# A change to a kernel

A Trainium2 kernel in raw Bass. Each change is traced through the code before it is run; then its result is given, and at the end why.

## The inputs

From the reference program:

~~~python
kernel_name = 'mk_gnn_preln_d2_gnn_r8_5cfd81'
~~~

The reference program's inputs, by name, type and shape:

~~~text
x: float32 [6250, 128]
src: int32 [206250]
dst: int32 [206250]
edge_attr_128: float32 [206250, 128]
edge_weight: float32 [206250]
L0_gnn_kernel: float32 [128, 128]
L0_gnn_bias: float32 [128]
L1_gnn_W_fwd: float32 [256, 128]
L1_gnn_b_fwd: float32 [128]
L1_gnn_W_back: float32 [256, 128]
L1_gnn_b_back: float32 [128]
L1_gnn_gamma: float32 [128]
L1_gnn_beta: float32 [128]
~~~

## The kernel

This version passes the check below. Parts that the changes do not touch are left out, as marked.

~~~python
from contextlib import ExitStack
import numpy as np
import concourse.bass as bass
from concourse import mybir
F32 = mybir.dt.float32
BF16 = mybir.dt.bfloat16
I32 = mybir.dt.int32
ALU = mybir.AluOpType
ACT = mybir.ActivationFunctionType
AX_X = mybir.AxisListType.X
N = 6250
E = 206250
F = 128
P = 128
NP, NT = 125, 50
J = 8
GE = P * J
NG = 2 * -(-E // (2 * GE))
EP = NG * GE
FULL = E // GE
TAILP, TAILJ = divmod(E - FULL * GE, J)
PADKEY = N
SPARE = N + 1
ROWS = 6400
REC = 4
K = 8
LN_EPS = 1e-5
# ... lines 28 to 30 left out
SLOTS = 64
STEP = 4
NEAR = E // STEP + 1
TILES = ROWS // P
HI = -(-N // P)
SUPER = TILES // 2
PAIRS = P
HH = 2 * HI
ROUND = 12582912.0
def semaphores(nc, ctx, prefix):
    taken = []
    def sem(name):
        taken.append(nc.alloc_semaphore(prefix + name))
        return taken[-1]
    def clear():
        nc.clear_and_free_semaphores(taken)
        nc.all_engine_barrier()
    ctx.callback(clear)
    return sem
class Net:
    pass
def setup_and_degrees(nc, d):
    with ExitStack() as ctx:
        sb = lambda name, shape, dt=F32: ctx.enter_context(nc.sbuf_tensor(name, shape, dt))
        sem = semaphores(nc, ctx, "setup_")
# ... lines 56 to 75 left out
        stat = sb("stat", [NP, 3, NT])
        src_f, dst_f, rel_f, w = (rec[:, :, r, :] for r in range(REC))
        hist, hist_dst, spread = d.bank[0:3]
        edges_in = sem("edges_in")
        x_in = sem("x_in")
        zeroed = sem("zeroed")
# ... lines 82 to 84 left out
        done = sem("done")
# ... lines 86 to 90 left out
        var_ready = sem("var_ready")
        std_ready = sem("std_ready")
# ... lines 93 to 95 left out
        sums_ready, mean_ready, scale_ready, normed = sem("sums_ready"), sem("mean_ready"), sem("scale_ready"), sem("normed")
        hot_used = sem("hot_used")
        step = sem("step")
        stored = sem("stored")
        cleared = sem("cleared")
        block = ctx.enter_context(nc.Block())
        @block.sync
        def _(sp):
            sp.dma_start(x[:], d.x.rearrange("(p t) f -> p t f", p=NP)).then_inc(x_in, 16)
            sp.wait_ge(pads, 3)
            for a, t in ((d.src, src_i[:]), (d.dst, dst_i[:]), (d.w, w)):
                sp.dma_start(t[:, 0:FULL, :], a[0:FULL * GE].rearrange("(g p j) -> p g j", p=P, j=J)).then_inc(edges_in, 16)
                at = FULL * GE
                sp.dma_start(t[0:TAILP, FULL, :], a[at:at + TAILP * J].rearrange("(p j) -> p j", j=J)).then_inc(edges_in, 16)
                sp.dma_start(t[TAILP:TAILP + 1, FULL, 0:TAILJ], a[at + TAILP * J:E].rearrange("(p j) -> p j", p=1)).then_inc(edges_in, 16)
            sp.wait_ge(rec_ready, 1)
            linear = lambda a: a.rearrange("(g p j) -> p g j", p=P, j=J)
            for a, t in ((d.src_i, src_i[:]), (d.dst_i, dst_i[:]), (d.src_f, src_f), (d.dst_f, dst_f), (d.rel_f, rel_f)):
                sp.dma_start(linear(a), t).then_inc(stored, 16)
            sp.dma_start(d.rec.rearrange("g p r -> p g r"), rec[:].rearrange("p g r j -> p g (r j)")).then_inc(stored, 16)
            sp.wait_ge(stored, 16 * 6)
            sp.dma_start(d.near, bass.AP(d.src_f.tensor, 0, [[STEP, NEAR], [1, SLOTS]])).then_inc(stored, 16)
            sp.wait_ge(zeroed, 1)
# ... lines 119 to 123 left out
            for t in (d.g, d.h1):
                sp.dma_start(t[N:ROWS, :].rearrange("(p r) f -> p (r f)", r=2), zeros[0:(ROWS - N) // 2, 0:2 * F]).then_inc(cleared, 16)
            sp.wait_ge(g_ready, 1)
            sp.dma_start(d.g[0:N, :].rearrange("(p t) f -> p t f", p=NP), xc[:]).then_inc(stored, 16)
            sp.wait_ge(stored, 16 * 8)
            sp.wait_ge(cleared, 16 * (5 * len(d.cleared) + 2))
        @block.gpsimd
        def _(pool):
            nc.gpsimd.memset(d.ident[:], 0.0).then_inc(ident_ready, 1)
            nc.gpsimd.memset(d.ones[:], 1.0).then_inc(iota_ready, 1)
            nc.gpsimd.iota(iota_i[:], pattern=[[1, P]], base=0, channel_multiplier=0).then_inc(iota_ready, 1)
            nc.gpsimd.iota(d.part_i[:], pattern=[[0, J]], base=0, channel_multiplier=1).then_inc(iota_ready, 1)
            pool.wait_ge(ident_ready, 1)
            nc.gpsimd.affine_select(out=d.ident[:], in_=d.ident[:], compare_op=ALU.not_equal, fill=1.0, base=0,
                                    pattern=[[-1, P]], channel_multiplier=1).then_inc(ident_ready, 1)
            pool.wait_ge(ident_ready, 2)
            nc.gpsimd.memset(d.attr_sums[:], 0.0).then_inc(ident_ready, 1)
            nc.gpsimd.memset(zeros[:], 0.0).then_inc(zeroed, 1)
        @block.scalar
        def _(act):
            act.wait_ge(x_in, 16)
            for t in range(NT):
                nc.scalar.activation(xc[:, t, :], x[:, t, :], ACT.Copy, accum_out=stat[:, 0, t:t + 1]).then_inc(sums_ready, 1)
            act.wait_ge(mean_ready, 1)
            for t in range(NT):
                nc.scalar.activation(xc[:, t, :], x[:, t, :], ACT.Square, bias=stat[:, 0, t:t + 1], accum_out=stat[:, 1, t:t + 1]).then_inc(sums_ready, 1)
            act.wait_ge(var_ready, 1)
            nc.scalar.activation(stat[:, 2, :], stat[:, 1, :], ACT.Sqrt).then_inc(std_ready, 1)
            act.wait_ge(scale_ready, 1)
            for t in range(NT):
                nc.scalar.activation(xc[:, t, :], x[:, t, :], ACT.Relu, bias=stat[:, 0, t:t + 1], scale=stat[:, 1, t:t + 1]).then_inc(normed, 1)
            act.wait_ge(var_ready, 2)
            nc.scalar.activation(stat[:, 2, :], deg[:], ACT.Sqrt).then_inc(std_ready, 1)
        @block.vector
        def _(dve):
            count = [0]
            def link(ins):
                count[0] += 1
                ins.then_inc(done, 1)
                dve.wait_ge(done, count[0])
# ... lines 164 to 170 stand in the diff
            link(nc.vector.tensor_copy(d.part[:], d.part_i[:]))
            nc.vector.tensor_tensor(d.before_me[:], d.iota[:], d.part[:, 0:1].to_broadcast([P, P]), ALU.is_lt)
            link(nc.vector.tensor_scalar(d.spare[:], d.part[:], float(SPARE), None, ALU.add))
            dve.wait_ge(edges_in, 16 * 9)
            nc.vector.tensor_copy(src_f, src_i[:])
            nc.vector.tensor_copy(dst_f, dst_i[:]).then_inc(dst_ready, 1)
            dve.wait_ge(dst_ready, 1)
            for m, node in enumerate((src_f, dst_f)):
                link(nc.vector.tensor_scalar(row_f[:], node, 1.0 / NT, 0.5 / NT - 0.5, ALU.mult, ALU.add))
                link(nc.vector.tensor_scalar(row_f[:], row_f[:], ROUND, ROUND, ALU.add, ALU.subtract))
                nc.vector.tensor_copy(row_of[:, m, :, :], row_f[:])
                link(nc.vector.scalar_tensor_tensor(col_of[:, m, :, :], row_f[:], -float(NT), node, ALU.mult, ALU.add))
            link(nc.vector.tensor_copy(w_parts[:, 0, :, :], w))
            link(nc.vector.tensor_tensor(row_f[:], w, w_parts[:, 0, :, :], ALU.subtract))
            link(nc.vector.tensor_copy(w_parts[:, 1, :, :], row_f[:]))
            link(nc.vector.tensor_tensor(w_parts[:, 2, :, :], row_f[:], w_parts[:, 1, :, :], ALU.subtract))
            link(nc.vector.tensor_copy(numbers[:], d.iota[:].unsqueeze(2).to_broadcast([P, P, WJ])))
# ... lines 188 to 190 left out
            nc.vector.tensor_tensor(rel_f, dst_f, base_b[:].unsqueeze(2).to_broadcast([P, NG, J]), ALU.subtract).then_inc(rec_ready, 1)
# ... lines 192 to 198 left out
            nc.vector.tensor_scalar(stat[:, 0, :], stat[:, 0, :], -1.0 / F, None, ALU.mult).then_inc(mean_ready, 1)
            dve.wait_ge(sums_ready, 2 * NT)
            nc.vector.tensor_scalar(stat[:, 1, :], stat[:, 1, :], 1.0 / F, LN_EPS, ALU.mult, ALU.add).then_inc(var_ready, 1)
            dve.wait_ge(std_ready, 1)
            link(nc.vector.reciprocal(stat[:, 1, :], stat[:, 2, :]))
            nc.vector.tensor_tensor(stat[:, 0, :], stat[:, 0, :], stat[:, 1, :], ALU.mult).then_inc(scale_ready, 1)
            dve.wait_ge(wide_summed, 1)
            nc.vector.tensor_scalar(d.windowed[:], spread[0:1, 256:257], 0.5, None, ALU.is_lt)
            def one_hots(i, h):
# ... lines 208 to 215 left out
                for part in range(3):
                    last = nc.vector.tensor_tensor(col_w[:, h, part, :, :], col_w[:, h, 3, :, :],
                                                   pair(w_parts[:, part, :, :]).to_broadcast([P, NT, WJ]), ALU.mult)
                last.then_inc(hot_ready, 1)
# ... lines 220 to 241 left out
        def _(pe):
# ... lines 243 to 260 left out
def edge_pass(nc, d, name, rows_from, row_at, key_row, tables, weighted=False, attr=False, window_sums=False):
    width = tables[0].shape[1]
    windowed = row_at is None
    key_lin = (d.src_f, d.dst_f)[key_row]
    with ExitStack() as ctx:
        sb = lambda nm, shape, dt=F32: ctx.enter_context(nc.sbuf_tensor(f"{name}_{nm}", shape, dt))
        sem = semaphores(nc, ctx, name + "_")
# ... lines 268 to 270 left out
        earlier = sb("earlier", [P, J, P])
        before = sb("before", [P, J])
# ... lines 273 to 286 left out
        B = 4
        bank, row_bank, win_bank = d.bank[0:B], d.bank[4:6], d.bank[6:8]
# ... lines 289 to 298 left out
        row_ready = sem("row_ready")
# ... lines 300 to 308 left out
        block = ctx.enter_context(nc.Block())
# ... lines 310 to 320 left out
        def _(sp):
            def half(i, h, first):
# ... lines 323 to 394 left out
        def _(dve):
            def add_window(g, h):
# ... lines 397 to 400 left out
                at = bass.ds(base, P)
                nc.vector.tensor_tensor(d.attr_sums[:, at], d.attr_sums[:, at], win_bank[h][:, 0:P], ALU.add).then_inc(window_added, 1)
            def half(i, h, first):
# ... lines 404 to 440 left out
        def _(pe):
            def half(i, h, first):
# ... lines 443 to 463 left out
                for j in range(J):
# ... lines 465 to 470 left out
                    last = nc.tensor.matmul(bank[j % B][:, 0:F], same[:, h, j, :], pay[:, h, j, :], start=True, stop=True)
                    if attr:
                        last = nc.tensor.matmul(bank[j % B][:, F:2 * F], same[:, h, j, :], attrs[:, h, j, :], start=True, stop=True)
                    last.then_inc(summed, 1)
# ... lines 475 to 479 left out
        def _(act):
            def half(i, h, first):
                g = 2 * i + h
                def make_pay(j):
# ... lines 484 to 489 left out
                    if windowed:
                        act.wait_ge(row_ready, J * g + j + 1)
                        row = row_bank[j % 2][:, 0:F]
                    else:
                        act.wait_ge(rows_in[h][j], 16 * (i + 1))
                        row = rows[:, h, j, :]
                    if weighted:
                        nc.scalar.activation(pay[:, h, j, :], row, ACT.Copy, scale=rec[:, h, 3, j:j + 1]).then_inc(paid, 1)
                    else:
                        nc.scalar.copy(pay[:, h, j, :], row).then_inc(paid, 1)
                make_pay(0)
                for j in range(J):
                    make_pay(j + 1)
                    act.wait_ge(summed, J * g + j + 1)
                    if not first:
                        act.wait_ge(added[j % K], 16 * (per_table * (g - 2) + j // K + 1))
                    nc.scalar.copy(sums[:, h, j, :], bank[j % B][:, 0:width]).then_inc(staged, 1)
            loop(act, half)
def gcn_nodes(nc, d):
# ... lines 509 to 620 stand in the diff
        tile_cnt_b = sb("tile_cnt_b", [TILES, P])
        after_me = sb("after_me", [P, P])
# ... lines 623 to 655 stand in the diff
            pool.sem_inc(turns, 1)
            for t in range(TILES):
                nc.gpsimd.indirect_dma_start(
                    out=near[:, t, :], out_offset=None, in_=d.near,
                    in_offset=bass.IndirectOffsetOnAxis(ap=near_row_i[:, t:t + 1], axis=0)).then_inc(near_in, 16)
        @block.vector
        def _(dve):
            count = [0]
            def link(ins):
# ... lines 665 to 732 stand in the diff
        sem = semaphores(nc, ctx, "ds_")
        QN = WJ
        GOES = PAIRS // QN
        PB = 4
        BATCHES = PAIRS // PB
        PER_GO = QN // PB
        HB = 4
        BLOCKS = -(-HI // HB)
        src_sums = sb("src_sums", [F, TILES * P])
        parts = sb("parts", [P, TILES, 3, F], BF16)
        now = sb("now", [P, 2, 2, 3, F], BF16)
        counts = sb("counts", [P, 2, HI, 2, P], BF16)
        turned = sb("turned", [P, 2, 2, HB * P], BF16)
        lo_hot = sb("lo_hot", [P, 2, P, QN], BF16)
        hi_hot = sb("hi_hot", [P, 2, HH, QN], BF16)
# ... lines 748 to 750 left out
        pair_bank, row_bank, back_bank = d.bank[0:2], d.bank[2:4], d.bank[6:8]
        turn_bank = [b[:].bitcast(BF16) for b in d.bank[4:6]]
        h1_in, ready, done, parts_ready, src_zeroed = sem("h1_in"), sem("ready"), sem("done"), sem("parts_ready"), sem("src_zeroed")
# ... lines 754 to 756 left out
        turn_ready, turn_copied = sem("turn_ready"), sem("turn_copied")
        back_ready, src_added = sem("back_ready"), sem("src_added")
        row_ready, row_copied = sem("row_ready"), sem("row_copied")
        row_stored = [sem(f"row_stored{h}") for h in range(2)]
        now_ready, src_stored, store_turns = sem("now_ready"), sem("src_stored"), sem("store_turns")
        block = ctx.enter_context(nc.Block())
# ... lines 763 to 765 left out
        def loop(eng, pair_of_tiles, peeled=0):
            pair_of_tiles(0, 0, True, False)
            pair_of_tiles(0, 1, True, False)
            last = SUPER // 2 - peeled
# ... lines 770 to 777 left out
        def _(sp):
            sp.dma_start(src_sums[:].rearrange("p (t f) -> p t f", f=F), d.h1.rearrange("(t p) f -> p t f", p=P)).then_inc(h1_in, 16)
            def store(i, h, first, last):
                t = 2 * i + h
                sp.wait_ge(row_copied, t + 1)
                sp.sem_inc(store_turns, 1)
                sp.dma_start(d.row_t[:, bass.ds(t * 2 * P, 2 * P)], row_stage[:, h, :]).then_inc(row_stored[h], 16)
            loop(sp, store)
            sp.wait_ge(src_added, SUPER * BLOCKS)
            sp.dma_start(d.src_t[:, 0:N], src_sums[:, 0:N]).then_inc(src_stored, 16)
            sp.wait_ge(src_stored, 16)
            for h in range(2):
                sp.wait_ge(row_stored[h], 16 * ((SUPER + 1 - h) // 2))
        @block.gpsimd
        def _(pool):
            pool.wait_ge(parts_ready, 1)
            def take(i, h, first, last):
                t = 2 * i + h
                if not first:
                    pool.wait_ge(counts_used, t - 1)
                nc.gpsimd.tensor_copy(now[:, h, :, :, :], parts[:, bass.ds(2 * t, 2), :, :]).then_inc(now_ready, 1)
            loop(pool, take)
        @block.vector
        def _(dve):
            count = [0]
            def link(ins):
                count[0] += 1
                ins.then_inc(done, 1)
                dve.wait_ge(done, count[0])
# ... lines 807 to 816 left out
            h1 = src_sums[:].rearrange("p (t f) -> p t f", f=F)
# ... lines 818 to 827 left out
            def add(i, h, first, last):
                t = 2 * i + h
                for b in range(BLOCKS):
# ... lines 831 to 836 left out
                    here = src_sums[:, b * HB * P:b * HB * P + n]
# ... lines 838 to 843 left out
        def _(pe):
            def pairs(t, h, batch, first=False):
                go, at = divmod(batch, PER_GO)
# ... lines 847 to 850 left out
                for c in range(PB):
                    q = at * PB + c
                    last = nc.tensor.matmul(pair_bank[batch % 2][:, c * HH:(c + 1) * HH], lo_hot[:, go % 2, :, q], hi_hot[:, go % 2, :, q],
# ... lines 854 to 862 left out
            def products(i, h, first, last):
# ... lines 864 to 867 left out
                def turn(b):
                    if b >= BLOCKS:
                        return
                    u, v = BLOCKS * t + b, (BLOCKS * h + b) % 2
                    if not (first and h == 0 and b < 2):
                        pe.wait_ge(turn_copied, u - 1)
                    for half in range(2):
                        for k in range(wide(b)):
                            at = (half * HB + k) * P
                            ins = nc.tensor.transpose(turn_bank[v][:, at:at + P], counts[:, h, b * HB + k, half, :], ident_b[:])
                    ins.then_inc(turn_ready, 1)
                turn(0)
                for b in range(BLOCKS):
                    turn(b + 1)
                    for k in range(wide(b)):
                        tile = b * HB + k
                        for s in range(3):
                            ins = nc.tensor.matmul(row_bank[h][:, 0:2 * P], parts[:, tile, s, :],
# ... lines 886 to 939 left out
def turn_tables(nc, d, name, tables, outs):
    with ExitStack() as ctx:
        sb = lambda nm, shape, dt=F32: ctx.enter_context(nc.sbuf_tensor(f"{name}_{nm}", shape, dt))
        sem = semaphores(nc, ctx, name + "_")
        M = len(outs)
        part = sb("part", [P, K, M * F])
        total = sb("total", [P, M * F])
        stage = sb("stage", [P, M, P])
        loaded, added, turned, folded, stored = sem("loaded"), sem("added"), sem("turned"), sem("folded"), sem("stored")
        store_turns = sem("store_turns")
        turn = d.bank[0:M]
        block = ctx.enter_context(nc.Block())
        @block.sync
        def _(sp):
            def block_of_rows(b):
                at = bass.ds(b * P, P)
                for k in range(K):
                    sp.dma_start(part[:, k, :], tables[k][at, 0:M * F]).then_inc(loaded, 16)
                sp.wait_ge(folded, M * (b + 1))
                sp.sem_inc(store_turns, 1)
                for m, out in enumerate(outs):
                    sp.dma_start(out[:, at], stage[:, m, :]).then_inc(stored, 16)
            block_of_rows(0)
            with sp.Fori(1, ROWS // P) as b:
                block_of_rows(b)
            sp.wait_ge(stored, 16 * M * (ROWS // P))
        @block.vector
        def _(dve):
            with dve.Fori(0, ROWS // P) as b:
                dve.wait_ge(loaded, 16 * K * (b + 1))
                nc.vector.reduce_sum(total[:], part[:].rearrange("p k f -> p f k"), AX_X).then_inc(added, 1)
        @block.tensor
        def _(pe):
            with pe.Fori(0, ROWS // P) as b:
                pe.wait_ge(added, b + 1)
                for m in range(M):
                    last = nc.tensor.transpose(turn[m][:, 0:P], total[:, m * F:(m + 1) * F], d.ident[:])
                last.then_inc(turned, 1)
        @block.scalar
        def _(act):
            def keep(b, first):
                act.wait_ge(turned, b + 1)
                if not first:
                    act.wait_ge(stored, 16 * M * b)
                for m in range(M):
                    nc.scalar.copy(stage[:, m, :], turn[m][:, 0:P]).then_inc(folded, 1)
            keep(0, True)
            with act.Fori(1, ROWS // P) as b:
                keep(b, False)
def relational_sums(nc, d):
    with ExitStack() as ctx:
        sb = lambda nm, shape, dt=F32: ctx.enter_context(nc.sbuf_tensor("n2a_" + nm, shape, dt))
        sem = semaphores(nc, ctx, "n2a_")
        HT = NT // 2
        acc = sb("acc", [NP, 2, HT, F])
        part = sb("part", [NP, 2, HT, F])
# ... lines 996 to 999 left out
        bias = sb("bias", [NP, 2, F])
        scratch = sb("scratch", [NP, 2, F])
        turned, prod = d.bank[0:2], d.bank[2:4]
        w_in, sums_in = sem("w_in"), sem("sums_in")
        acc_in = sem("acc_in")
        part_in = [sem(f"part_in{b}") for b in range(2)]
        part_used = sem("part_used")
        turn_ready, turn_copied = sem("turn_ready"), sem("turn_copied")
        prod_ready, prod_used = sem("prod_ready"), sem("prod_used")
        agg_ready, stored = sem("agg_ready"), sem("stored")
        block = ctx.enter_context(nc.Block())
# ... lines 1011 to 1035 left out
        def _(dve):
# ... lines 1037 to 1044 left out
            for r in range(2):
                if r:
                    dve.wait_ge(stored, 16 * r)
                for tt in range(HT):
# ... lines 1049 to 1053 left out
                    last = nc.vector.scalar_tensor_tensor(agg[:, tt, :], bias[:, 1, :], d.cnt_dst[:, t:t + 1], scratch[:, t % 2, :], ALU.mult, ALU.add)
# ... lines 1055 to 1058 left out
        def _(pe):
            pe.wait_ge(w_in, 16 * 6)
            pe.wait_ge(sums_in, 16 * 3)
            def turn(t):
                r, tt = divmod(t, HT)
                if t >= NT:
                    return
                if tt == 0:
                    pe.wait_ge(part_used, (K - 1) * (r + 1))
                if t >= 2:
                    pe.wait_ge(turn_copied, t - 1)
                nc.tensor.transpose(turned[t % 2][:, 0:NP], acc[:, r, tt, :], d.ident[0:NP, 0:NP]).then_inc(turn_ready, 1)
# ... lines 1071 to 1081 left out
        def _(act):
            for t in range(NT):
                act.wait_ge(turn_ready, t + 1)
                if t >= 2:
                    act.wait_ge(prod_ready, t - 1)
                nc.scalar.copy(turn_sb[:, t % 2, :], turned[t % 2][:, 0:NP]).then_inc(turn_copied, 1)
def last_nodes(nc, d):
    with ExitStack() as ctx:
        sb = lambda name, shape, dt=F32: ctx.enter_context(nc.sbuf_tensor("n2_" + name, shape, dt))
        sem = semaphores(nc, ctx, "n2_")
        agg = sb("agg", [NP, NT, F])
        h1 = sb("h1", [NP, NT, F])
        x1 = sb("x1", [NP, NT, F])
# ... lines 1095 to 1097 left out
        stat = sb("stat", [NP, 3, NT])
        agg_in, loaded, done = sem("agg_in"), sem("loaded"), sem("done")
        var_ready, std_ready = sem("var_ready"), sem("std_ready")
        out_ready, stored = sem("out_ready"), sem("stored")
        block = ctx.enter_context(nc.Block())
        nodes = lambda t: t[0:N, :].rearrange("(p t) f -> p t f", p=NP)
        @block.sync
        def _(sp):
            sp.dma_start(agg[:], nodes(d.agg)).then_inc(agg_in, 16)
            sp.dma_start(h1[:], nodes(d.h1)).then_inc(loaded, 16)
            sp.dma_start(x1[:], nodes(d.x1)).then_inc(loaded, 16)
            for a, t in ((d.gamma, gamma), (d.beta, beta)):
                sp.dma_start(t[:], a.rearrange("(o f) -> o f", o=1).to_broadcast([NP, F])).then_inc(loaded, 16)
            sp.wait_ge(out_ready, 1)
            sp.dma_start(nodes(d.out), work[:]).then_inc(stored, 16)
            sp.wait_ge(stored, 16)
        @block.scalar
        def _(act):
            act.wait_ge(var_ready, 1)
            nc.scalar.activation(stat[:, 2, :], stat[:, 1, :], ACT.Sqrt).then_inc(std_ready, 1)
        @block.vector
        def _(dve):
            count = [0]
            def link(ins):
                count[0] += 1
                ins.then_inc(done, 1)
                dve.wait_ge(done, count[0])
            per_node = lambda r: stat[:, r, :].unsqueeze(2).to_broadcast([NP, NT, F])
# ... lines 1126 to 1138 left out
            nc.vector.tensor_scalar(stat[:, 1, :], stat[:, 1, :], 1.0 / F, LN_EPS, ALU.mult, ALU.add).then_inc(var_ready, 1)
            dve.wait_ge(std_ready, 1)
# ... lines 1141 to 1144 left out
            nc.vector.tensor_tensor(work[:], agg[:], x1[:], ALU.add).then_inc(out_ready, 1)
def program(nc, d):
    dram = lambda name, shape, dt=F32: nc.dram_tensor(name, shape, dt).ap()
    d.src_i, d.dst_i = dram("src_pad", (EP,), I32), dram("dst_pad", (EP,), I32)
    d.src_f, d.dst_f, d.rel_f = dram("src_key", (EP,)), dram("dst_key", (EP,)), dram("dst_offset", (EP,))
    d.rec = dram("edge_records", (NG, P, REC * J))
    d.g, d.h1, d.x1 = dram("g", (ROWS, F)), dram("h1", (ROWS, F)), dram("x1", (ROWS, F))
    d.agg, d.count_dst = dram("agg", (ROWS, F)), dram("count_dst", (N,))
    d.near = dram("near", (NEAR, SLOTS))
    d.attr_t, d.row_t, d.src_t = dram("attr_sums_t", (F, ROWS)), dram("row_sums_t", (F, ROWS)), dram("src_sums_t", (F, ROWS))
    d.tab_gcn = [dram(f"gcn_sums{k}", (ROWS, 2 * F)) for k in range(K)]
    d.tab_rows = [dram(f"row_sums{k}", (ROWS, F)) for k in range(K)]
    d.tab_dst = [dram(f"dst_sums{k}", (ROWS, 2 * F)) for k in range(K)]
    d.cleared = d.tab_gcn + d.tab_rows + d.tab_dst
    with ExitStack() as ctx:
        sb = lambda name, shape, dt=F32: ctx.enter_context(nc.sbuf_tensor(name, shape, dt))
        d.dinv = sb("dinv", [NP, NT])
        d.cnt = sb("cnt", [NP, NT])
        d.cnt_src, d.cnt_dst = sb("cnt_src", [NP, NT]), sb("cnt_dst", [NP, NT])
        d.ident = sb("ident", [P, P])
        d.ones = sb("ones", [P, P])
        d.iota = sb("iota", [P, P])
        d.part_i = sb("part_i", [P, J], I32)
        d.part = sb("part", [P, J])
        d.before_me = sb("before_me", [P, P])
        d.spare = sb("spare", [P, J])
        d.base_i = sb("base_i", [1, NG], I32)
        d.windowed = sb("windowed", [1, 1], I32)
        d.dense = sb("dense", [1, 1], I32)
        d.lo = sb("lo", [P, SUPER, PAIRS], BF16)
        d.hi = sb("hi", [P, SUPER, PAIRS], BF16)
        d.bank = [ctx.enter_context(nc.psum_tensor(f"bank{b}", [P, 512], F32)) for b in range(8)]
        with nc.sbuf_tensor("attr_sums", [F, ROWS], F32) as d.attr_sums:
            setup_and_degrees(nc, d)
# ... lines 1179 to 1188 stand in the diff
        with nc.Else():
            edge_pass(nc, d, "rs", d.h1, d.dst_i, 0, d.tab_rows)
            edge_pass(nc, d, "rd", d.h1, d.src_i, 1, d.tab_dst, attr=True)
            turn_tables(nc, d, "by_src", d.tab_rows, (d.src_t,))
            turn_tables(nc, d, "by_dst", d.tab_dst, (d.row_t, d.attr_t))
        relational_sums(nc, d)
        last_nodes(nc, d)
INPUTS = {"x": "x", "src": "src", "dst": "dst", "edge_attr_128": "edge_attr", "edge_weight": "w", "L0_gnn_kernel": "kernel",
          "L0_gnn_bias": "bias", "L1_gnn_W_fwd": "w_fwd", "L1_gnn_b_fwd": "b_fwd", "L1_gnn_W_back": "w_back",
          "L1_gnn_b_back": "b_back", "L1_gnn_gamma": "gamma", "L1_gnn_beta": "beta"}
def kernel(**inputs):
    import concourse.bacc as bacc
    from concourse.bass_utils import run_bass_kernel_spmd as run
    nc = bacc.Bacc("TRN2", target_bir_lowering=False, num_devices=1)
    d = Net()
    arrays = {}
    for name, short in INPUTS.items():
        a = np.ascontiguousarray(inputs[name])
        arrays[f"in_{name}"] = a
        d.__dict__[short] = nc.dram_tensor(f"in_{name}", a.shape, mybir.dt.from_np(a.dtype), kind="ExternalInput").ap()
    d.out = nc.dram_tensor("out", (N, F), F32, kind="ExternalOutput").ap()
    program(nc, d)
    return run(nc, [arrays], core_ids=[0]).results[0]["out"]
~~~

## The check

Each version is built for the chip and then run in the instruction-level simulator with its race detector on. The run must end, and the outputs must be finite and agree with the reference within bounds. A version can fail by a data race, a semaphore race, a deadlock, NaN or inf, wrong values, a read of memory that it has not written, or a refusal by the build. The simulator fills memory that was never written with NaN and refuses most reads of bytes that still belong to an earlier tile.

## Change 1, to the kernel above

~~~diff
--- before.py
+++ after.py
@@ -164,7 +164,6 @@
             nc.vector.memset(src_i[:, FULL:, :], PADKEY).then_inc(pads, 1)
             nc.vector.memset(dst_i[:, FULL:, :], PADKEY).then_inc(pads, 1)
             nc.vector.memset(w[:, FULL:, :], 0.0).then_inc(pads, 1)
-            nc.vector.memset(d.dense[:], 0)
             nc.vector.memset(deg[:], 1.0)
             dve.wait_ge(iota_ready, 3)
             nc.vector.tensor_copy(d.iota[:], iota_i[:])
@@ -509,112 +508,20 @@
     with ExitStack() as ctx:
         sb = lambda name, shape, dt=F32: ctx.enter_context(nc.sbuf_tensor("n1_" + name, shape, dt))
         sem = semaphores(nc, ctx, "n1_")
+        HT = NT // 2
+        PB = 3
         acc = sb("acc", [NP, NT, F])
-        part = sb("part", [NP, 2, NT, F])
+        part = sb("part", [NP, PB, HT, F])
         x = sb("x", [NP, NT, F])
-        tile = sb("tile", [NP, 2, F])
+        scaled = sb("scaled", [NP, 2, F])
         accT = sb("accT", [F, 2, NP])
+        squares = sb("squares", [NP, 2, F])
         w = sb("w", [F, F])
         bias = sb("bias", [NP, F])
         stat = sb("stat", [NP, 3, NT])
-        turned = d.bank[0:2]
-        prod = d.bank[2:4]
-        acc_in, x_in, w_in = sem("acc_in"), sem("x_in"), sem("w_in")
-        part_in = [sem(f"part_in{b}") for b in range(2)]
-        part_used = sem("part_used")
-        done = sem("done")
-        agg_ready = sem("agg_ready")
-        turn_ready = sem("turn_ready")
-        accT_ready = sem("accT_ready")
-        prod_ready = sem("prod_ready")
-        prod_used = sem("prod_used")
-        x1_part = sem("x1_part")
-        x1_ready = sem("x1_ready")
-        var_ready = sem("var_ready")
-        std_ready = sem("std_ready")
-        h_ready = sem("h_ready")
-        stored = sem("stored")
-        block = ctx.enter_context(nc.Block())
-        nodes = lambda t: t[0:N, :].rearrange("(p t) f -> p t f", p=NP)
-        @block.sync
-        def _(sp):
-            sp.dma_start(acc[:], nodes(d.g)).then_inc(acc_in, 16)
-            for k, t in enumerate(d.tab_gcn):
-                if k >= 2:
-                    sp.wait_ge(part_used, k - 1)
-                sp.dma_start(part[:, k % 2, :, :], nodes(t)[:, :, 0:F]).then_inc(part_in[k % 2], 16)
-            sp.dma_start(w[:], d.kernel).then_inc(w_in, 16)
-            sp.dma_start(bias[:], d.bias.rearrange("(o f) -> o f", o=1).to_broadcast([NP, F])).then_inc(w_in, 16)
-            sp.dma_start(x[:], nodes(d.x)).then_inc(x_in, 16)
-            sp.wait_ge(x1_ready, 1)
-            sp.dma_start(nodes(d.x1), x[:]).then_inc(stored, 16)
-            sp.wait_ge(h_ready, 1)
-            sp.dma_start(nodes(d.h1), acc[:]).then_inc(stored, 16)
-            sp.wait_ge(stored, 32)
-        @block.vector
-        def _(dve):
-            count = [0]
-            def link(ins):
-                count[0] += 1
-                ins.then_inc(done, 1)
-                dve.wait_ge(done, count[0])
-            dve.wait_ge(acc_in, 16)
-            for k in range(K):
-                dve.wait_ge(part_in[k % 2], 16 * (k // 2 + 1))
-                nc.vector.tensor_tensor(acc[:], acc[:], part[:, k % 2, :, :], ALU.add).then_inc(part_used, 1)
-                dve.wait_ge(part_used, k + 1)
-            dve.wait_ge(w_in, 32)
-            dve.wait_ge(x_in, 16)
-            with dve.Fori(0, NT // 2) as i:
-                for b in range(2):
-                    t = 2 * i + b
-                    nc.vector.tensor_scalar(tile[:, b, :], acc[:, bass.ds(t, 1), :].rearrange("p a f -> p (a f)"),
-                                            d.dinv[:, bass.ds(t, 1)], None, ALU.mult).then_inc(agg_ready, 1)
-                    dve.wait_ge(prod_ready, t + 1)
-                    nc.vector.tensor_tensor(part[:, b, 0, :], prod[b][0:NP, 0:F], bias[:], ALU.add).then_inc(prod_used, 1)
-                    dve.wait_ge(prod_used, t + 1)
-                    last = nc.vector.scalar_tensor_tensor(x[:, bass.ds(t, 1), :].rearrange("p a f -> p (a f)"), part[:, b, 0, :], 0.0,
-                                                          x[:, bass.ds(t, 1), :].rearrange("p a f -> p (a f)"), ALU.max, ALU.add)
-                    last.then_inc(x1_part, 1)
-            dve.wait_ge(x1_part, NT)
-            link(nc.vector.reduce_sum(stat[:, 0, :], x[:], AX_X))
-            nc.vector.tensor_scalar(stat[:, 0, :], stat[:, 0, :], 1.0 / F, None, ALU.mult).then_inc(x1_ready, 1)
-            dve.wait_ge(x1_ready, 1)
-            link(nc.vector.tensor_tensor(acc[:], x[:], stat[:, 0, :].unsqueeze(2).to_broadcast([NP, NT, F]), ALU.subtract))
-            link(nc.vector.tensor_tensor(part[:, 0, :, :], acc[:], acc[:], ALU.mult))
-            link(nc.vector.reduce_sum(stat[:, 1, :], part[:, 0, :, :], AX_X))
-            nc.vector.tensor_scalar(stat[:, 1, :], stat[:, 1, :], 1.0 / F, LN_EPS, ALU.mult, ALU.add).then_inc(var_ready, 1)
-            dve.wait_ge(std_ready, 1)
-            link(nc.vector.reciprocal(stat[:, 0, :], stat[:, 2, :]))
-            link(nc.vector.tensor_tensor(acc[:], acc[:], stat[:, 0, :].unsqueeze(2).to_broadcast([NP, NT, F]), ALU.mult))
-            nc.vector.tensor_scalar(acc[:], acc[:], 0.0, None, ALU.max).then_inc(h_ready, 1)
-        @block.tensor
-        def _(pe):
-            pe.wait_ge(w_in, 32)
-            with pe.Fori(0, NT // 2) as i:
-                for b in range(2):
-                    t = 2 * i + b
-                    pe.wait_ge(agg_ready, t + 1)
-                    nc.tensor.transpose(turned[b][:, 0:NP], tile[:, b, :], d.ident[0:NP, 0:NP]).then_inc(turn_ready, 1)
-                    pe.wait_ge(accT_ready, t + 1)
-                    nc.tensor.matmul(prod[b][0:NP, 0:F], accT[:, b, :], w[:], start=True, stop=True).then_inc(prod_ready, 1)
-                    pe.wait_ge(prod_used, t + 1)
-        @block.scalar
-        def _(act):
-            with act.Fori(0, NT // 2) as i:
-                for b in range(2):
-                    t = 2 * i + b
-                    act.wait_ge(turn_ready, t + 1)
-                    nc.scalar.copy(accT[:, b, :], turned[b][:, 0:NP]).then_inc(accT_ready, 1)
-            act.wait_ge(var_ready, 1)
-            nc.scalar.activation(stat[:, 2, :], stat[:, 1, :], ACT.Sqrt).then_inc(std_ready, 1)
-def incoming_edges(nc, d):
-    with ExitStack() as ctx:
-        sb = lambda nm, shape, dt=F32: ctx.enter_context(nc.sbuf_tensor("in_" + nm, shape, dt))
-        sem = semaphores(nc, ctx, "in_")
-        SP_, SC = NP, E // NP
-        one = sb("one", [SP_, SC])
-        next_one = sb("next_one", [SP_, SC])
+        EC = E // NP
+        one = sb("one", [NP, EC])
+        next_one = sb("next_one", [NP, EC])
         cnt_tp = sb("cnt_tp", [TILES, P])
         cnt_pt = sb("cnt_pt", [P, TILES])
         tile_cnt = sb("tile_cnt", [TILES, 1])
@@ -623,33 +530,62 @@
         start = sb("start", [P, TILES])
         near_row = sb("near_row", [P, TILES])
         near_row_i = sb("near_row_i", [P, TILES], I32)
-        first = sb("first", [P, TILES])
-        end = sb("end", [P, TILES])
+        first_at = sb("first_at", [P, TILES])
+        end_at = sb("end_at", [P, TILES])
         bad = sb("bad", [P, 2])
         near = sb("near", [P, TILES, SLOTS])
         hi = sb("hi", [P, TILES, SLOTS])
         outside = sb("outside", [P, TILES, SLOTS])
         outside2 = sb("outside2", [P, TILES, SLOTS])
-        attr_stored, cnt_stored, cnt_in, dst_in = sem("attr_stored"), sem("cnt_stored"), sem("cnt_in"), sem("dst_in")
-        zeroed, done, cnt_ready, cnt_turned, cnt_copied = sem("zeroed"), sem("done"), sem("cnt_ready"), sem("cnt_turned"), sem("cnt_copied")
+        place_bank, turned, prod, small = d.bank[0:4], d.bank[4], d.bank[5:7], d.bank[7]
+        turned_at = lambda t: turned[:, (t % 2) * P:(t % 2) * P + NP]
+        cnt_turn, start_bank, bad_sum = small[:, 0:TILES], small[:, P:P + TILES], small[0:1, 2 * P:2 * P + 1]
+        batches = [(t, min(t + 4, SUPER)) for t in range(0, SUPER, 4)]
+        acc_in = [sem(f"acc_in{r}") for r in range(2)]
+        part_in = [sem(f"part_in{b}") for b in range(PB)]
+        x_in, w_in, part_used, done = sem("x_in"), sem("w_in"), sem("part_used"), sem("done")
+        turn_ready, accT_ready, prod_ready, prod_used = sem("turn_ready"), sem("accT_ready"), sem("prod_ready"), sem("prod_used")
+        x1_ready, mean_ready, squared, var_ready = sem("x1_ready"), sem("mean_ready"), sem("squared"), sem("var_ready")
+        std_ready, scale_ready, h_ready, stored = sem("std_ready"), sem("scale_ready"), sem("h_ready"), sem("stored")
+        cnt_stored, cnt_in, dst_in = sem("cnt_stored"), sem("cnt_in"), sem("dst_in")
+        zeroed, cnt_ready, cnt_turned, cnt_copied = sem("zeroed"), sem("cnt_ready"), sem("cnt_turned"), sem("cnt_copied")
         start_ready, row_ready, bad_ready, bad_summed = sem("start_ready"), sem("row_ready"), sem("bad_ready"), sem("bad_summed")
         turns, near_in, places_ready = sem("turns"), sem("near_in"), sem("places_ready")
-        turned, copied = sem("turned"), sem("copied")
-        small, bank = d.bank[4:7], d.bank[0:4]
-        batches = [(t, min(t + 4, SUPER)) for t in range(0, SUPER, 4)]
+        places_turned, places_copied = sem("places_turned"), sem("places_copied")
         block = ctx.enter_context(nc.Block())
+        nodes = lambda t: t[0:N, :].rearrange("(p t) f -> p t f", p=NP)
+        half = lambda t, r: t[:, r * HT:(r + 1) * HT, :]
         @block.sync
         def _(sp):
+            def load_part(n):
+                r, k = divmod(n, K)
+                if n >= PB:
+                    sp.wait_ge(part_used, n - PB + 1)
+                sp.dma_start(part[:, n % PB, :, :], half(nodes(d.tab_gcn[k]), r)[:, :, 0:F]).then_inc(part_in[n % PB], 16)
             sp.dma_start(d.count_dst.rearrange("(p t) -> p t", p=NP), d.cnt_dst[:]).then_inc(cnt_stored, 16)
             for at, t in ((0, one), (1, next_one)):
-                sp.dma_start(t[:], d.dst_f[at:at + E].rearrange("(p c) -> p c", p=SP_)).then_inc(dst_in, 16)
+                sp.dma_start(t[:], d.dst_f[at:at + E].rearrange("(p c) -> p c", p=NP)).then_inc(dst_in, 16)
+            sp.dma_start(half(acc, 0), half(nodes(d.g), 0)).then_inc(acc_in[0], 16)
             sp.wait_ge(cnt_stored, 16)
             sp.wait_ge(zeroed, 1)
             whole, rest = divmod(N, P)
             sp.dma_start(cnt_tp[0:whole, :], d.count_dst[0:whole * P].rearrange("(t p) -> t p", p=P)).then_inc(cnt_in, 16)
             sp.dma_start(cnt_tp[whole:whole + 1, 0:rest], d.count_dst[whole * P:N].rearrange("(t p) -> t p", t=1)).then_inc(cnt_in, 16)
-            sp.dma_start(d.attr_t, d.attr_sums[:]).then_inc(attr_stored, 16)
-            sp.wait_ge(attr_stored, 16)
+            for n in range(K):
+                load_part(n)
+            sp.dma_start(w[:], d.kernel).then_inc(w_in, 16)
+            sp.dma_start(bias[:], d.bias.rearrange("(o f) -> o f", o=1).to_broadcast([NP, F])).then_inc(w_in, 16)
+            sp.dma_start(x[:], nodes(d.x)).then_inc(x_in, 16)
+            sp.dma_start(half(acc, 1), half(nodes(d.g), 1)).then_inc(acc_in[1], 16)
+            for n in range(K, 2 * K):
+                load_part(n)
+            sp.dma_start(d.attr_t, d.attr_sums[:]).then_inc(stored, 16)
+            sp.wait_ge(x1_ready, NT)
+            sp.dma_start(nodes(d.x1), x[:]).then_inc(stored, 16)
+            for r in range(2):
+                sp.wait_ge(h_ready, HT * (r + 1))
+                sp.dma_start(half(nodes(d.h1), r), half(acc, r)).then_inc(stored, 16)
+            sp.wait_ge(stored, 16 * 4)
         @block.gpsimd
         def _(pool):
             pool.wait_ge(row_ready, 1)
@@ -665,68 +601,143 @@
                 count[0] += 1
                 ins.then_inc(done, 1)
                 dve.wait_ge(done, count[0])
-            nc.vector.memset(cnt_tp[:], 0.0).then_inc(zeroed, 1)
-            nc.vector.memset(bad[:], 0.0)
-            nc.vector.tensor_scalar(after_me[:], d.iota[:], d.part[:, 0:1], None, ALU.is_gt)
-            dve.wait_ge(dst_in, 32)
-            link(nc.vector.tensor_tensor(one[:], next_one[:], one[:], ALU.subtract))
-            link(nc.vector.tensor_reduce(bad[0:SP_, 0:1], one[:], AX_X, ALU.min))
-            link(nc.vector.tensor_scalar(bad[0:SP_, 0:1], bad[0:SP_, 0:1], -0.5, None, ALU.is_lt))
-            dve.wait_ge(cnt_in, 32)
-            link(nc.vector.reduce_sum(tile_cnt[:], cnt_tp[:], AX_X))
-            nc.vector.tensor_copy(tile_cnt_b[:], tile_cnt[:].to_broadcast([TILES, P])).then_inc(cnt_ready, 1)
-            dve.wait_ge(cnt_turned, 1)
-            nc.vector.tensor_copy(cnt_pt[:], small[0][:, 0:TILES]).then_inc(cnt_copied, 1)
-            dve.wait_ge(cnt_copied, 1)
-            dve.wait_ge(start_ready, 1)
-            link(nc.vector.tensor_copy(start[:], small[1][:, 0:TILES]))
-            link(nc.vector.tensor_scalar(near_row[:], start[:], 1.0 / STEP, 0.5 / STEP - 0.5, ALU.mult, ALU.add))
-            link(nc.vector.tensor_scalar(near_row[:], near_row[:], ROUND, ROUND, ALU.add, ALU.subtract))
-            nc.vector.tensor_copy(near_row_i[:], near_row[:]).then_inc(row_ready, 1)
-            link(nc.vector.scalar_tensor_tensor(first[:], near_row[:], -float(STEP), start[:], ALU.mult, ALU.add))
-            link(nc.vector.tensor_tensor(end[:], first[:], cnt_pt[:], ALU.add))
-            link(nc.vector.tensor_reduce(bad[:, 1:2], end[:], AX_X, ALU.max))
-            link(nc.vector.tensor_scalar(bad[:, 1:2], bad[:, 1:2], SLOTS + 0.5, None, ALU.is_gt))
-            nc.vector.tensor_tensor(bad[:, 0:1], bad[:, 0:1], bad[:, 1:2], ALU.max).then_inc(bad_ready, 1)
-            dve.wait_ge(bad_summed, 1)
-            nc.vector.tensor_scalar(d.dense[:], small[2][0:1, 0:1], 0.5, None, ALU.is_lt)
-            place = d.iota[:, 0:SLOTS].unsqueeze(1).to_broadcast([P, TILES, SLOTS])
-            per_node = lambda t: t[:].unsqueeze(2).to_broadcast([P, TILES, SLOTS])
-            nc.vector.tensor_tensor(outside[:], place, per_node(first), ALU.is_lt)
-            link(nc.vector.tensor_tensor(outside2[:], place, per_node(end), ALU.is_ge))
-            link(nc.vector.tensor_tensor(outside[:], outside[:], outside2[:], ALU.add))
-            dve.wait_ge(near_in, 16 * TILES)
-            link(nc.vector.tensor_scalar(hi[:], near[:], 1.0 / P, 0.5 / P - 0.5, ALU.mult, ALU.add))
-            link(nc.vector.tensor_scalar(hi[:], hi[:], ROUND, ROUND, ALU.add, ALU.subtract))
-            nc.vector.scalar_tensor_tensor(near[:], hi[:], -float(P), near[:], ALU.mult, ALU.add)
-            link(nc.vector.scalar_tensor_tensor(outside[:], outside[:], float(P // 2), hi[:], ALU.mult, ALU.add))
-            for b in range(2):
-                last = nc.vector.tensor_scalar(hi[:, b:TILES:2, :], outside[:, b:TILES:2, :], 2.0, float(b), ALU.mult, ALU.add)
-                last.then_inc(places_ready, 1)
+            def starts():
+                nc.vector.memset(cnt_tp[:], 0.0).then_inc(zeroed, 1)
+                nc.vector.memset(bad[:], 0.0)
+                nc.vector.tensor_scalar(after_me[:], d.iota[:], d.part[:, 0:1], None, ALU.is_gt)
+                dve.wait_ge(dst_in, 32)
+                link(nc.vector.tensor_tensor(one[:], next_one[:], one[:], ALU.subtract))
+                link(nc.vector.tensor_reduce(bad[0:NP, 0:1], one[:], AX_X, ALU.min))
+                link(nc.vector.tensor_scalar(bad[0:NP, 0:1], bad[0:NP, 0:1], -0.5, None, ALU.is_lt))
+                dve.wait_ge(cnt_in, 32)
+                link(nc.vector.reduce_sum(tile_cnt[:], cnt_tp[:], AX_X))
+                nc.vector.tensor_copy(tile_cnt_b[:], tile_cnt[:].to_broadcast([TILES, P])).then_inc(cnt_ready, 1)
+                dve.wait_ge(cnt_turned, 1)
+                nc.vector.tensor_copy(cnt_pt[:], cnt_turn).then_inc(cnt_copied, 1)
+                dve.wait_ge(cnt_copied, 1)
+                dve.wait_ge(start_ready, 1)
+                link(nc.vector.tensor_copy(start[:], start_bank))
+                link(nc.vector.tensor_scalar(near_row[:], start[:], 1.0 / STEP, 0.5 / STEP - 0.5, ALU.mult, ALU.add))
+                link(nc.vector.tensor_scalar(near_row[:], near_row[:], ROUND, ROUND, ALU.add, ALU.subtract))
+                nc.vector.tensor_copy(near_row_i[:], near_row[:]).then_inc(row_ready, 1)
+                link(nc.vector.scalar_tensor_tensor(first_at[:], near_row[:], -float(STEP), start[:], ALU.mult, ALU.add))
+                link(nc.vector.tensor_tensor(end_at[:], first_at[:], cnt_pt[:], ALU.add))
+                link(nc.vector.tensor_reduce(bad[:, 1:2], end_at[:], AX_X, ALU.max))
+                link(nc.vector.tensor_scalar(bad[:, 1:2], bad[:, 1:2], SLOTS + 0.5, None, ALU.is_gt))
+                nc.vector.tensor_tensor(bad[:, 0:1], bad[:, 0:1], bad[:, 1:2], ALU.max).then_inc(bad_ready, 1)
+                dve.wait_ge(bad_summed, 1)
+                link(nc.vector.tensor_copy(stat[0:1, 0, 0:1], d.windowed[:]))
+                link(nc.vector.tensor_scalar(stat[0:1, 1, 0:1], bad_sum, 0.5, None, ALU.is_lt))
+                link(nc.vector.tensor_tensor(stat[0:1, 0, 0:1], stat[0:1, 0, 0:1], stat[0:1, 1, 0:1], ALU.mult))
+                link(nc.vector.tensor_copy(d.dense[:], stat[0:1, 0, 0:1]))
+            def places():
+                place = d.iota[:, 0:SLOTS].unsqueeze(1).to_broadcast([P, TILES, SLOTS])
+                per_node = lambda t: t[:].unsqueeze(2).to_broadcast([P, TILES, SLOTS])
+                nc.vector.tensor_tensor(outside[:], place, per_node(first_at), ALU.is_lt)
+                link(nc.vector.tensor_tensor(outside2[:], place, per_node(end_at), ALU.is_ge))
+                link(nc.vector.tensor_tensor(outside[:], outside[:], outside2[:], ALU.add))
+                dve.wait_ge(near_in, 16 * TILES)
+                link(nc.vector.tensor_scalar(hi[:], near[:], 1.0 / P, 0.5 / P - 0.5, ALU.mult, ALU.add))
+                link(nc.vector.tensor_scalar(hi[:], hi[:], ROUND, ROUND, ALU.add, ALU.subtract))
+                nc.vector.scalar_tensor_tensor(near[:], hi[:], -float(P), near[:], ALU.mult, ALU.add)
+                link(nc.vector.scalar_tensor_tensor(outside[:], outside[:], float(P // 2), hi[:], ALU.mult, ALU.add))
+                for b in range(2):
+                    last = nc.vector.tensor_scalar(hi[:, b:TILES:2, :], outside[:, b:TILES:2, :], 2.0, float(b), ALU.mult, ALU.add)
+                    last.then_inc(places_ready, 1)
+            def add_up(r):
+                dve.wait_ge(acc_in[r], 16)
+                for n in range(r * K, (r + 1) * K):
+                    dve.wait_ge(part_in[n % PB], 16 * (n // PB + 1))
+                    nc.vector.tensor_tensor(half(acc, r), half(acc, r), part[:, n % PB, :, :], ALU.add).then_inc(part_used, 1)
+                    dve.wait_ge(part_used, n + 1)
+            def products(r):
+                for t in range(r * HT, (r + 1) * HT):
+                    dve.wait_ge(prod_ready, t + 1)
+                    nc.vector.scalar_tensor_tensor(scaled[:, t % 2, :], prod[t % 2][0:NP, 0:F], d.dinv[:, t:t + 1], bias[:],
+                                                   ALU.mult, ALU.add).then_inc(prod_used, 1)
+                    dve.wait_ge(prod_used, t + 1)
+                    nc.vector.scalar_tensor_tensor(x[:, t, :], scaled[:, t % 2, :], 0.0, x[:, t, :], ALU.max, ALU.add,
+                                                   accum_out=stat[:, 0, t:t + 1]).then_inc(x1_ready, 1)
+                dve.wait_ge(x1_ready, HT * (r + 1))
+                here = slice(r * HT, (r + 1) * HT)
+                nc.vector.tensor_scalar(stat[:, 0, here], stat[:, 0, here], -1.0 / F, None, ALU.mult).then_inc(mean_ready, 1)
+            starts()
+            add_up(0)
+            dve.wait_ge(w_in, 32)
+            dve.wait_ge(x_in, 16)
+            products(0)
+            places()
+            add_up(1)
+            products(1)
+            dve.wait_ge(squared, NT)
+            nc.vector.tensor_scalar(stat[:, 1, :], stat[:, 1, :], 1.0 / F, LN_EPS, ALU.mult, ALU.add).then_inc(var_ready, 1)
+            dve.wait_ge(std_ready, 1)
+            link(nc.vector.reciprocal(stat[:, 1, :], stat[:, 2, :]))
+            dve.wait_ge(mean_ready, 2)
+            nc.vector.tensor_tensor(stat[:, 0, :], stat[:, 0, :], stat[:, 1, :], ALU.mult).then_inc(scale_ready, 1)
         @block.tensor
         def _(pe):
             pe.wait_ge(cnt_ready, 1)
-            nc.tensor.transpose(small[0][:, 0:TILES], cnt_tp[:], d.ident[0:TILES, 0:TILES]).then_inc(cnt_turned, 1)
+            nc.tensor.transpose(cnt_turn, cnt_tp[:], d.ident[0:TILES, 0:TILES]).then_inc(cnt_turned, 1)
             pe.wait_ge(cnt_copied, 1)
-            nc.tensor.matmul(small[1][:, 0:TILES], after_me[:], cnt_pt[:], start=True, stop=False)
-            nc.tensor.matmul(small[1][:, 0:TILES], tile_cnt_b[:], after_me[0:TILES, 0:TILES], start=False, stop=True).then_inc(start_ready, 1)
+            nc.tensor.matmul(start_bank, after_me[:], cnt_pt[:], start=True, stop=False)
+            nc.tensor.matmul(start_bank, tile_cnt_b[:], after_me[0:TILES, 0:TILES], start=False, stop=True).then_inc(start_ready, 1)
             pe.wait_ge(bad_ready, 1)
-            nc.tensor.matmul(small[2][0:1, 0:1], bad[:, 0:1], d.ones[:, 0:1], start=True, stop=True).then_inc(bad_summed, 1)
+            nc.tensor.matmul(bad_sum, bad[:, 0:1], d.ones[:, 0:1], start=True, stop=True).then_inc(bad_summed, 1)
+            def turn(t):
+                if t >= 2:
+                    pe.wait_ge(accT_ready, t - 1)
+                nc.tensor.transpose(turned_at(t), acc[:, t, :], d.ident[0:NP, 0:NP]).then_inc(turn_ready, 1)
+            def tiles(r):
+                pe.wait_ge(part_used, K * (r + 1))
+                turn(r * HT)
+                for t in range(r * HT, (r + 1) * HT):
+                    if t + 1 < (r + 1) * HT:
+                        turn(t + 1)
+                    if t >= 2:
+                        pe.wait_ge(prod_used, t - 1)
+                    pe.wait_ge(accT_ready, t + 1)
+                    nc.tensor.matmul(prod[t % 2][0:NP, 0:F], accT[:, t % 2, :], w[:], start=True, stop=True).then_inc(prod_ready, 1)
+            pe.wait_ge(w_in, 32)
+            tiles(0)
             pe.wait_ge(places_ready, 2)
             for n, (t0, t1) in enumerate(batches):
                 for m, what in enumerate((near, hi)):
                     if n >= 2:
-                        pe.wait_ge(copied, 2 * (n - 2) + m + 1)
+                        pe.wait_ge(places_copied, 2 * (n - 2) + m + 1)
                     for t in range(t0, t1):
-                        last = nc.tensor.transpose(bank[2 * m + n % 2][:, (t - t0) * P:(t - t0 + 1) * P],
+                        last = nc.tensor.transpose(place_bank[2 * m + n % 2][:, (t - t0) * P:(t - t0 + 1) * P],
                                                    what[:, 2 * t:2 * t + 2, :].rearrange("p b s -> p (b s)"), d.ident[:])
-                    last.then_inc(turned, 1)
+                    last.then_inc(places_turned, 1)
+            tiles(1)
         @block.scalar
         def _(act):
+            def turns_of(r):
+                for t in range(r * HT, (r + 1) * HT):
+                    act.wait_ge(turn_ready, t + 1)
+                    if t >= 2:
+                        act.wait_ge(prod_ready, t - 1)
+                    nc.scalar.copy(accT[:, t % 2, :], turned_at(t)).then_inc(accT_ready, 1)
+            def square(r):
+                act.wait_ge(mean_ready, r + 1)
+                for t in range(r * HT, (r + 1) * HT):
+                    if t >= 2:
+                        act.wait_ge(squared, t - 1)
+                    nc.scalar.activation(squares[:, t % 2, :], x[:, t, :], ACT.Square, bias=stat[:, 0, t:t + 1],
+                                         accum_out=stat[:, 1, t:t + 1]).then_inc(squared, 1)
+            turns_of(0)
             for n, (t0, t1) in enumerate(batches):
                 for m, kept in enumerate((d.lo, d.hi)):
-                    act.wait_ge(turned, 2 * n + m + 1)
-                    nc.scalar.copy(kept[:, t0:t1, :].rearrange("p t q -> p (t q)"), bank[2 * m + n % 2][:, 0:(t1 - t0) * P]).then_inc(copied, 1)
+                    act.wait_ge(places_turned, 2 * n + m + 1)
+                    nc.scalar.copy(kept[:, t0:t1, :].rearrange("p t q -> p (t q)"), place_bank[2 * m + n % 2][:, 0:(t1 - t0) * P]).then_inc(places_copied, 1)
+            square(0)
+            turns_of(1)
+            square(1)
+            act.wait_ge(var_ready, 1)
+            nc.scalar.activation(stat[:, 2, :], stat[:, 1, :], ACT.Sqrt).then_inc(std_ready, 1)
+            act.wait_ge(scale_ready, 1)
+            for t in range(NT):
+                nc.scalar.activation(acc[:, t, :], x[:, t, :], ACT.Relu, bias=stat[:, 0, t:t + 1], scale=stat[:, 1, t:t + 1]).then_inc(h_ready, 1)
 def dense_sums(nc, d):
     with ExitStack() as ctx:
         sb = lambda nm, shape, dt=F32: ctx.enter_context(nc.sbuf_tensor("ds_" + nm, shape, dt))
@@ -1179,10 +1190,9 @@
             windowed = nc.values_load(d.windowed[0:1, 0:1], min_val=0, max_val=1)
             with nc.If(windowed == 1):
                 edge_pass(nc, d, "gw", d.g, None, 0, d.tab_gcn, weighted=True, attr=True, window_sums=True)
-                incoming_edges(nc, d)
             with nc.Else():
                 edge_pass(nc, d, "gg", d.g, d.dst_i, 0, d.tab_gcn, weighted=True, attr=True)
-        gcn_nodes(nc, d)
+            gcn_nodes(nc, d)
         dense = nc.values_load(d.dense[0:1, 0:1], min_val=0, max_val=1)
         with nc.If(dense == 1):
             dense_sums(nc, d)
~~~

### Trace

1. The hunks in order.
 - Setup: `memset(d.dense[:], 0)` goes.
 - `gcn_nodes` absorbs `incoming_edges`. `part` becomes `[NP, 3, 25, F]`; `scaled` and `squares` are new; `first`/`end` become `first_at`/`end_at`.
 - Banks: `place_bank` 0-3, `turned` bank 4, `prod` 5-6, `small` 7. The semaphores are renamed and extended.
 - SP: loads in two halves, and `attr_t`, `x1` and two `h1` stores on `stored`.
 - DVE: `starts`, `add_up`, `products`, `places`. PE: `turn`, `tiles`, batches. ACT: `turns_of`, batches, `square`, Relu.
 - Program: `gcn_nodes` moves inside the `attr_sums` scope, after If/Else.

2. Who writes `d.dense` now? `d.windowed` (int32, written in setup) is copied to `stat[0:1,0,0:1]`. Then `stat[0:1,1,0:1]` gets `bad_sum < 0.5`, the two are multiplied and copied to `d.dense[:]`, each under `link`. The whole 1x1 tensor is written on both branches, so the removed memset is covered.

3. Does SBUF hold it?
 - Locals: `acc` 25600, `part` 38400, `x` 25600, `scaled`+`squares` 2048, `accT` 1000, `w`+`bias` 1024, `stat` 600, `one`+`next_one` 13200, four place buffers 51200, small ones about 2750. Total about 161400 bytes.
 - Outside: `attr_sums` 25600, `lo`+`hi` 12800, the rest about 3760.
 - The sum is about 203600 against roughly 212992 usable. It fits with about 9 KB left.

4. Can the part ring deadlock or mix increments? Load n uses slot n%3, and for n>=3 waits `part_used >= n-2`. n=3 waits for 1, n=11 for 9, n=15 for 13. DVE waits `part_in[n%3] >= 16*(n//3+1)`: n=0 is 16, n=3 is 32, n=15 is 96. Reissue on a slot follows its use, so only one DMA per semaphore is in flight. `w`, `bias` and `x` precede load 8, so `products(0)` never depends on a blocked SP line. Load 11 waits for `add_up(1)`, which DVE reaches after `places`. The ring closes.

5. Do the cross-engine orders meet?
 - DVE: starts, add 0, products 0, places, add 1, products 1.
 - PE: counts, tiles 0, batches, tiles 1.
 - ACT: turns 0, batches, square 0, turns 1, square 1.
 - `tiles(0)` needs `part_used` 8, given by add 0. The batches need `places_ready` 2, from places. `square(0)` needs `mean_ready` 1, already given before places. `tiles(1)` needs `part_used` 16. `squared` reaches 50 after `mean_ready` 2. `stored` gets 64 from four DMAs. No cycle appears.

6. Bank 7 has three regions: columns 0:50, 128:178 and 256. PE writes the second only after `cnt_copied`, and the third only after `bad_ready`, which follows the read of `start_bank`. The accumulation pair is adjacent, and the later `start=True` clears bits, not data. Accesses by the two engines alternate, so this bank is clean.

7. Banks 5 and 6: at t=2 PE waits `prod_used >= 1` before writing bank 5; at t=25 it waits for 24 before writing bank 6. DVE reads bank t%2 while PE may write the other one. Clean as well.

8. Bank 4 holds both turn slots: `turned_at = lambda t: turned[:, (t % 2) * P:(t % 2) * P + NP]`, with `turned` = `d.bank[4]` alone. Even t has columns 0:125, odd t has 128:253, all in the same 2 KiB bank and on the same 128 partitions. Can PE write one slot while ACT reads the other?
 - First trip: `turn(0)` raises `turn_ready` to 1. In the t=0 iteration `turn(1)` comes next with no wait, since its guard is `if t >= 2`. ACT starts `nc.scalar.copy(accT[:, 0, :], turned_at(0))` at `turn_ready >= 1`. Nothing orders that read against the transpose of tile 1.
 - Middle trip: PE at t=10 calls `turn(11)`, waiting `accT_ready >= 10`, which means copies 0..9. Copy 10 starts on `turn_ready >= 11`, already given by `turn(10)`. Again the write of tile 11 and the read of tile 10 are unordered.
 - Last: `turn(49)` waits for 48, while copy 48 is free to run.
 The Trainium skill's PSUM page says that a TensorE write and a ScalarE read in one bank and 32-partition quadrant collide even at disjoint columns, with an error and wrong data. The byte ranges are disjoint, but the bank is the unit. The removed version had `turned = d.bank[0:2]`, one bank per slot.

9. Could another wait close it? PE's `accT_ready >= t + 1` stands after `turn(t + 1)`, just before the matmul, hence too late. `prod_used` at t concerns t-2. Neither covers copy t, so the suspicion of step 8 stands.

10. Remaining places.
 - The arithmetic: the row scale by `dinv` commutes with the product, and the bias is added after it. Square gets -mean as bias, and the final Relu gets -mean*rstd with scale rstd. `stat` rows are ordered by `mean_ready`, `squared`, `var_ready`, `std_ready`, `scale_ready`.
 - ACT overwrites `acc` only after a chain that includes every transpose's product.
 - `accum_out` on `scalar_tensor_tensor` writes `stat[:, 0, t]`, and `x1_ready` is waited before that row is scaled. That an op may write out its accumulator agrees with the Trainium skill's VectorE page.
 - Gather rows: start at most 206250 gives row 51562, below `NEAR` = 51563.

11. Weighing: values, space, ring and waits hold. The one open place is bank 4, unordered between PE's transpose t+1 and ACT's copy t on almost every trip, first at tiles 0 and 1. The forecast is a PSUM bank conflict there. The doubt is whether the detector judges by bank or only by bytes, in which case the version would pass.

Verdict before the run: it fails with a data race (chance of passing: 35 in 100).

### Result

The version failed with a data race.

~~~text
PsumBankConflict: PSUM bank conflict (core 0): Activation READ(bank4) and the earlier PE WRITE(bank4) both use PSUM bank 4, partitions 0-31, and nothing orders them: the earlier instruction is PE instruction #9704 and engine Activation is only synchronized with PE instructions through #9703.
Prior Instruction I-4134 :  PE Matmult out=[dt.float32@bank4_set+128:[[512, 128], [1, 125]]] in=[dt.float32@ident_set:[[128, 125], [1, 125]], dt.float32@n1_acc_set+128:[[6400, 125], [1, 128]]] start_tensor_calc=True stop_tensor_calc=True is_transpose=True tile_size=(128, 128) tile_position=(0, 0)  update:S[n1_turn_ready]++1
Current Instruction I-4444 : ACT TensorCopy wait:S[n1_turn_ready]>=1 out=[dt.float32@n1_accT_set:[[250, 128], [1, 125]]] in=[dt.float32@bank4_set:[[512, 128], [1, 125]]]  update:S[n1_accT_ready]++1
~~~

## Trying a fix

Step 8 found it: I-4134, PE #9704, is tile 1's transpose into bank4+128, and I-4444 is ACT's tile 0 copy, synchronized through #9703. The two turn slots need separate banks; bank 7 is idle once `starts()` ends, so odd tiles can use it.

~~~diff
--- before.py
+++ after.py
@@ -538,6 +538,6 @@
         outside = sb("outside", [P, TILES, SLOTS])
         outside2 = sb("outside2", [P, TILES, SLOTS])
-        place_bank, turned, prod, small = d.bank[0:4], d.bank[4], d.bank[5:7], d.bank[7]
-        turned_at = lambda t: turned[:, (t % 2) * P:(t % 2) * P + NP]
+        place_bank, turned, prod, small = d.bank[0:4], (d.bank[4], d.bank[7]), d.bank[5:7], d.bank[7]
+        turned_at = lambda t: turned[t % 2][:, 0:NP]
         cnt_turn, start_bank, bad_sum = small[:, 0:TILES], small[:, P:P + TILES], small[0:1, 2 * P:2 * P + 1]
         batches = [(t, min(t + 4, SUPER)) for t in range(0, SUPER, 4)]
~~~

Adjacent tiles now use banks 4 and 7, and `accT_ready >= t - 1` covers the slot's last reader, copy t-2. The new risk is bank 7's sharing with `small`. DVE links its `bad_sum` read before `add_up(0)`, and PE waits `part_used >= 8` before the first turn, so the old users are finished. No space or count changes. A later fault hidden by the first remains possible, but the traced waits make a pass likely. Chance of passing: 87 in 100.

The patched version passed the check.

The passing run bears out the cause and shows no second fault; the patched version was not run on a chip. The patch cures the fault: PE's transpose and ACT's copy of adjacent tiles now use different banks, with no wait added and their overlap kept. It gives up only the packing of both turn slots into one bank, and shares bank 7 with `small`, whose last read comes before `part_used` is raised.

## Why change 1 failed

The deciding rule, in the message and in the Trainium skill's PSUM page, goes by bank and 32-partition quadrant, not by bytes. The replaced kernel had one bank per slot, and PE also waited `accT_ready >= t + 1` and `prod_used >= t + 1` before the next transpose. A chip is exposed too: the PSUM page measures TensorE writes against ScalarE reads in one bank and quadrant as an error with wrong data. This kernel on a chip: not run.

The trace in hindsight. The forecast was right, and step 8 decided it. Step 9 rightly ruled out the later `accT_ready >= t + 1`. The recounts agree: locals 161420 bytes and 203580 in all, `turn(11)` waiting for 10, load 15 waiting for 13, last gather row 51562 below 51563. The result settles the doubt of step 11: the checker judges this pair, two engines in PSUM, by bank and 32-partition quadrant, not by bytes. The trace named no second fault, and the patched version passed with the ring, the waits and the arithmetic unchanged.

To carry over. When a double buffer in PSUM is packed from two banks into column halves of one, check whether the write of one half is ordered against the other engine's read of the other half, because disjoint columns in one bank and quadrant still collide.
